# An on-chip DMA transpose and new output-store gating at the tail of the sync engine's program

A Trainium2 kernel in raw Bass, reviewed for correctness before it was run.

## The reference

~~~python
import numpy as np
import jax
import jax.numpy as jnp
def _softmax(x, axis=-1):
    return jax.nn.softmax(x, axis=axis)
def _gelu(x):
    return jax.nn.gelu(x, approximate=True)
def _silu(x):
    return jax.nn.silu(x)
def _sigmoid(x):
    return jax.nn.sigmoid(x)
def _layernorm(x, axis=-1, eps=1e-05):
    m = jnp.mean(x, axis=axis, keepdims=True)
    v = jnp.var(x, axis=axis, keepdims=True)
    return (x - m) / jnp.sqrt(v + eps)
def _scatter_add(tgt, idx, src, axis=0):
    return tgt.at[idx].add(src)
def _segment_sum(src, seg, n):
    return jax.ops.segment_sum(src, seg, n)
kernel_name = 'mk_xattn_ffn_d2_seqx_r4_3a98b7'
def setup_inputs(seed: int=0):
    np.random.seed(seed)
    _w = jnp.asarray
    def _rec_inputs():
        import jax
        import jax.numpy as jnp
        _rk = jax.random.key(seed)
        x = -7.109e-05 + 0.9999 * jax.random.normal(jax.random.fold_in(_rk, 1), (4, 512, 512), jnp.float32)
        _lenS = 512 - jax.random.randint(jax.random.fold_in(_rk, 7), (4,), 0, max(1, 512 // 4) + 1, jnp.int32)
        _lenS2 = 512 - jax.random.randint(jax.random.fold_in(_rk, 8), (4,), 0, max(1, 512 // 4) + 1, jnp.int32)
        _ctx_2048P = jax.random.normal(jax.random.fold_in(_rk, 11), (4, 16, 512), jnp.float32)
        _ctx_2048c = jax.random.dirichlet(jax.random.fold_in(_rk, 511), 0.3 * jnp.ones((16,), jnp.float32), (4, 512))
        _ctx_2048t = jnp.einsum('bsk,bkd->bsd', _ctx_2048c, _ctx_2048P)
        _ctx_2048t = _ctx_2048t * jax.lax.rsqrt(jnp.mean(jnp.square(_ctx_2048t)) + 1e-12) * 0.953939
        ctx_2048 = -3.05549e-07 + 0.0199987 * (_ctx_2048t + 0.3 * jax.random.normal(jax.random.fold_in(_rk, 611), (4, 512, 512), jnp.float32))
        _validS = jnp.arange(512)[None, :] < _lenS[:, None]
        _validS2 = jnp.arange(512)[None, :] < _lenS2[:, None]
        _causal = jnp.tril(jnp.ones((512, 512), dtype=bool))
        mask_BxS2_bk0 = jnp.logical_not(jnp.broadcast_to(_validS2[:, :], (4, 512)))
        return (x, ctx_2048, mask_BxS2_bk0)
    x, ctx_2048, mask_BxS2_bk0 = _rec_inputs()
    def _L0_xattn_setup():
        import jax, jax.numpy as jnp
        import numpy as np
        FP8_MAX = 448.0
        ACT_EPS = 0.0001
        W_EPS = 1e-06
        BLK = 128
        def quant_dequant_act_1x128(x):
            E, M, K = x.shape
            xb = x.reshape(E, M, K // BLK, BLK)
            amax = jnp.max(jnp.abs(xb), axis=-1, keepdims=True)
            safe = jnp.maximum(amax, ACT_EPS)
            q = (xb * (FP8_MAX / safe)).astype(jnp.float8_e4m3fn)
            return (q.astype(jnp.float32) * (safe / FP8_MAX)).reshape(E, M, K)
        def quant_dequant_weight_128x128(w):
            E, N, K = w.shape
            wb = w.reshape(E, N // BLK, BLK, K // BLK, BLK)
            amax = jnp.max(jnp.abs(wb), axis=(2, 4), keepdims=True)
            safe = jnp.maximum(amax, W_EPS)
            q = (wb * (FP8_MAX / safe)).astype(jnp.float8_e4m3fn)
            return (q.astype(jnp.float32) * (safe / FP8_MAX)).reshape(E, N, K)
        key = jax.random.key(seed)
        kx, kw = jax.random.split(key)
        E, M, K, N = (8, 1024, 512, 512)
        x = jax.random.normal(kx, (E, M, K), dtype=jnp.float32)
        weight = jax.random.normal(kw, (E, N, K), dtype=jnp.float32) * 0.02
        return {'x': x, 'weight': weight}
    _L0_xattn_all = _L0_xattn_setup()
    _L0_xattn_in = {k: v for k, v in _L0_xattn_all.items() if k in ()}
    del _L0_xattn_all
    def _L0_ffn_setup():
        import jax, jax.numpy as jnp
        import numpy as np
        HIDDEN = 512
        INTER = 1408
        B, S = (2, 512)
        def _ternary(key, shape):
            return jax.random.randint(key, shape, -1, 2).astype(jnp.float32)
        key = jax.random.key(seed)
        ks = jax.random.split(key, 7)
        x = jax.random.normal(ks[0], (B, S, HIDDEN), dtype=jnp.float32)
        gate_w = _ternary(ks[1], (INTER, HIDDEN))
        up_w = _ternary(ks[2], (INTER, HIDDEN))
        down_w = _ternary(ks[3], (HIDDEN, INTER))
        gate_s = jax.random.uniform(ks[4], (INTER,), minval=0.01, maxval=0.1, dtype=jnp.float32)
        up_s = jax.random.uniform(ks[5], (INTER,), minval=0.01, maxval=0.1, dtype=jnp.float32)
        down_s = jax.random.uniform(ks[6], (HIDDEN,), minval=0.01, maxval=0.1, dtype=jnp.float32)
        return {'x': x, 'gate_w': gate_w, 'up_w': up_w, 'down_w': down_w, 'gate_s': gate_s, 'up_s': up_s, 'down_s': down_s}
    _L0_ffn_all = _L0_ffn_setup()
    _L0_ffn_in = {k: v for k, v in _L0_ffn_all.items() if k in ('gate_w', 'up_w', 'down_w', 'gate_s', 'up_s', 'down_s')}
    del _L0_ffn_all
    def _L1_xattn_setup():
        import jax, jax.numpy as jnp
        import numpy as np
        key = jax.random.key(seed)
        k1, k2, k3 = jax.random.split(key, 3)
        B, S, D, M = (8, 512, 512, 128)
        hidden_states = jax.random.normal(k1, (B, S, D), dtype=jnp.float32)
        memory_tokens = jax.random.normal(k2, (B, M, D), dtype=jnp.float32)
        memory_mask = jax.random.randint(k3, (B, M), 0, 2).astype(jnp.bool_)
        return {'hidden_states': hidden_states, 'memory_tokens': memory_tokens, 'memory_mask': memory_mask}
    _L1_xattn_all = _L1_xattn_setup()
    _L1_xattn_in = {k: v for k, v in _L1_xattn_all.items() if k in ()}
    del _L1_xattn_all
    def _L1_ffn_setup():
        import jax, jax.numpy as jnp
        import numpy as np
        EPS = 1e-05
        def fwht(x):
            orig_shape = x.shape
            n = orig_shape[-1]
            x = x.reshape(-1, n)
            h = 1
            while h < n:
                x = x.reshape(-1, n // (2 * h), 2, h)
                a, b = (x[:, :, 0, :], x[:, :, 1, :])
                x = jnp.stack([a + b, a - b], axis=2).reshape(-1, n)
                h *= 2
            return (x * (1.0 / np.sqrt(n))).reshape(orig_shape)
        def act_quant(x):
            scale = 127.0 / jnp.clip(jnp.max(jnp.abs(x), axis=-1, keepdims=True), EPS)
            q = jnp.clip(jnp.round(x * scale), -128.0, 127.0) / scale
            return x + jax.lax.stop_gradient(q - x)
        def weight_quant(w):
            scale = jnp.clip(jnp.mean(jnp.abs(w)), EPS)
            q = jnp.clip(jnp.round(w / scale), -1.0, 1.0) * scale
            return w + jax.lax.stop_gradient(q - w)
        def h_bitlinear(x, w):
            xq = act_quant(fwht(x))
            wq = weight_quant(w)
            return jnp.einsum('bsh,oh->bso', xq, wq)
        key = jax.random.key(seed)
        k1, k2, k3, k4 = jax.random.split(key, 4)
        H, I = (512, 2048)
        B, S = (2, 512)
        hidden_states = jax.random.normal(k1, (B, S, H), dtype=jnp.float32)
        w_gate = jax.random.normal(k2, (I, H), dtype=jnp.float32) * 0.02
        w_up = jax.random.normal(k3, (I, H), dtype=jnp.float32) * 0.02
        w_down = jax.random.normal(k4, (H, I), dtype=jnp.float32) * 0.02
        return {'hidden_states': hidden_states, 'w_gate': w_gate, 'w_up': w_up, 'w_down': w_down}
    _L1_ffn_all = _L1_ffn_setup()
    _L1_ffn_in = {k: v for k, v in _L1_ffn_all.items() if k in ('w_gate', 'w_up', 'w_down')}
    del _L1_ffn_all
    return {'x': x, 'ctx_2048': ctx_2048, 'mask_BxS2_bk0': mask_BxS2_bk0, 'L0_ffn_gate_w': _L0_ffn_in['gate_w'], 'L0_ffn_up_w': _L0_ffn_in['up_w'], 'L0_ffn_down_w': _L0_ffn_in['down_w'], 'L0_ffn_gate_s': _L0_ffn_in['gate_s'], 'L0_ffn_up_s': _L0_ffn_in['up_s'], 'L0_ffn_down_s': _L0_ffn_in['down_s'], 'L1_ffn_w_gate': _L1_ffn_in['w_gate'], 'L1_ffn_w_up': _L1_ffn_in['w_up'], 'L1_ffn_w_down': _L1_ffn_in['w_down']}
def reference(x, ctx_2048, mask_BxS2_bk0, L0_ffn_gate_w, L0_ffn_up_w, L0_ffn_down_w, L0_ffn_gate_s, L0_ffn_up_s, L0_ffn_down_s, L1_ffn_w_gate, L1_ffn_w_up, L1_ffn_w_down):
    import jax
    import jax.numpy as jnp
    def _L0_xattn_ref(x, weight):
        import jax, jax.numpy as jnp
        import numpy as np
        FP8_MAX = 448.0
        ACT_EPS = 0.0001
        W_EPS = 1e-06
        BLK = 128
        def quant_dequant_act_1x128(x):
            E, M, K = x.shape
            xb = x.reshape(E, M, K // BLK, BLK)
            amax = jnp.max(jnp.abs(xb), axis=-1, keepdims=True)
            safe = jnp.maximum(amax, ACT_EPS)
            q = (xb * (FP8_MAX / safe)).astype(jnp.float8_e4m3fn)
            return (q.astype(jnp.float32) * (safe / FP8_MAX)).reshape(E, M, K)
        def quant_dequant_weight_128x128(w):
            E, N, K = w.shape
            wb = w.reshape(E, N // BLK, BLK, K // BLK, BLK)
            amax = jnp.max(jnp.abs(wb), axis=(2, 4), keepdims=True)
            safe = jnp.maximum(amax, W_EPS)
            q = (wb * (FP8_MAX / safe)).astype(jnp.float8_e4m3fn)
            return (q.astype(jnp.float32) * (safe / FP8_MAX)).reshape(E, N, K)
        xq = quant_dequant_act_1x128(x)
        wq = quant_dequant_weight_128x128(weight)
        return jnp.einsum('emk,enk->emn', xq, wq)
    def _L0_ffn_ref(x, gate_w, up_w, down_w, gate_s, up_s, down_s):
        import jax, jax.numpy as jnp
        import numpy as np
        HIDDEN = 512
        INTER = 1408
        B, S = (2, 512)
        def _ternary(key, shape):
            return jax.random.randint(key, shape, -1, 2).astype(jnp.float32)
        b, s, h = x.shape
        xf = x.reshape(b * s, h)
        g = jnp.einsum('th,ih->ti', xf, gate_w) * gate_s
        u = jnp.einsum('th,ih->ti', xf, up_w) * up_s
        hdn = jax.nn.silu(g) * u
        out = jnp.einsum('ti,hi->th', hdn, down_w) * down_s
        return out.reshape(b, s, -1)
    def _L1_xattn_ref(hidden_states, memory_tokens, memory_mask):
        import jax, jax.numpy as jnp
        import numpy as np
        B, S, D = hidden_states.shape
        scale = 1.0 / jnp.sqrt(jnp.asarray(D, hidden_states.dtype))
        scores = jnp.einsum('bsd,bmd->bsm', hidden_states, memory_tokens) * scale
        neg_inf = jnp.asarray(-1e+30, scores.dtype)
        scores = jnp.where(memory_mask[:, None, :], scores, neg_inf)
        attn = jax.nn.softmax(scores, axis=-1)
        readout = jnp.einsum('bsm,bmd->bsd', attn, memory_tokens)
        valid_b = jnp.any(memory_mask, axis=-1)
        out = jnp.where(valid_b[:, None, None], readout, jnp.zeros_like(readout))
        return out
    def _L1_ffn_ref(hidden_states, w_gate, w_up, w_down):
        import jax, jax.numpy as jnp
        import numpy as np
        EPS = 1e-05
        def fwht(x):
            orig_shape = x.shape
            n = orig_shape[-1]
            x = x.reshape(-1, n)
            h = 1
            while h < n:
                x = x.reshape(-1, n // (2 * h), 2, h)
                a, b = (x[:, :, 0, :], x[:, :, 1, :])
                x = jnp.stack([a + b, a - b], axis=2).reshape(-1, n)
                h *= 2
            return (x * (1.0 / np.sqrt(n))).reshape(orig_shape)
        def act_quant(x):
            scale = 127.0 / jnp.clip(jnp.max(jnp.abs(x), axis=-1, keepdims=True), EPS)
            q = jnp.clip(jnp.round(x * scale), -128.0, 127.0) / scale
            return x + jax.lax.stop_gradient(q - x)
        def weight_quant(w):
            scale = jnp.clip(jnp.mean(jnp.abs(w)), EPS)
            q = jnp.clip(jnp.round(w / scale), -1.0, 1.0) * scale
            return w + jax.lax.stop_gradient(q - w)
        def h_bitlinear(x, w):
            xq = act_quant(fwht(x))
            wq = weight_quant(w)
            return jnp.einsum('bsh,oh->bso', xq, wq)
        gate = h_bitlinear(hidden_states, w_gate)
        up = h_bitlinear(hidden_states, w_up)
        return h_bitlinear(jax.nn.silu(gate) * up, w_down)
    x = x + _L0_xattn_ref(_layernorm(x, axis=-1), ctx_2048)
    x = x + _L0_ffn_ref(_layernorm(x, axis=-1), L0_ffn_gate_w, L0_ffn_up_w, L0_ffn_down_w, L0_ffn_gate_s, L0_ffn_up_s, L0_ffn_down_s)
    x = x + _L1_xattn_ref(_layernorm(x, axis=-1), ctx_2048, mask_BxS2_bk0)
    x = x + _L1_ffn_ref(_layernorm(x, axis=-1), L1_ffn_w_gate, L1_ffn_w_up, L1_ffn_w_down)
    return x
_drawn_inputs = setup_inputs
def setup_inputs(seed=0):
    import zlib
    import numpy as np
    out = dict(_drawn_inputs(seed))
    spreads = {}
    factors = {'L1_ffn_w_gate': 3.786, 'L1_ffn_w_up': 3.741, 'L1_ffn_w_down': 3.746}
    for name, (base, spread) in spreads.items():
        noise = np.random.default_rng([zlib.crc32(name.encode()), seed]).standard_normal(out[name].shape)
        drawn = base * np.exp(spread * noise) if base else spread * noise
        out[name] = jnp.asarray(drawn.astype(out[name].dtype))
    for name, factor in factors.items():
        out[name] = (out[name] * factor).astype(out[name].dtype)
    return out
~~~

## The kernel before

This version passed the check below.

Parts that the change does not touch are left out, as marked.

~~~python
import concourse.bass as bass
from concourse import mybir
from contextlib import ExitStack
T, D, B, S2 = 2048, 512, 4, 512
I0, I1 = 1408, 2048
P = 128
NT = T // P
TPB = NT // B
KD = D // P
C0, C1 = I0 // P, I1 // P
PAIRS = NT // 2
FP8_MAX, ACT_FLOOR, W_FLOOR = 448.0, 1e-4, 1e-6
Q_EPS, LN_EPS = 1e-5, 1e-5
HALF_OFFSET = 1536.0
ROUND_HALF = 2.0 ** 23 + 0x6600
ROUND_E4M3 = 1.5 * 2.0 ** 20
E4M3_LEAST = 2.0 ** -6
EXPONENT = 0x7F800000
MASKED = -1e30
ISQ_D, ISQ_I1 = float(D) ** -0.5, float(I1) ** -0.5
SM_SCALE = float(D) ** -0.5
def fused_blocks(nc, x, ctx_t, ctx_n, mask, gate_t, up_t, down_t, gate_s, up_s, down_s,
# ... lines 23 to 25 left out
    ALU = mybir.AluOpType
    ACT = mybir.ActivationFunctionType
    AX = mybir.AxisListType
    RMAX, RADD = bass.bass_isa.ReduceOp.max, bass.bass_isa.ReduceOp.add
    with ExitStack() as ctx:
        def sb(name, shape, dt=fp32):
            return ctx.enter_context(nc.sbuf_tensor(name, shape, dt))
        def sem(name):
            return ctx.enter_context(nc.semaphore(name))
        X = sb("X", [P, NT, D])
# ... lines 36 to 57 left out
        thr = sb("thr", [P, 3])
        nthr = sb("nthr", [P, 3])
        cmx = sb("cmx", [P, B, 16])
        cmx_top = sb("cmx_top", [16, B])
        cmx_diag = sb("cmx_diag", [16, B, 16])
        cinv = sb("cinv", [P, B, 16])
        csd = sb("csd", [P, B, 16])
        KB = 256
        arena = sb("arena", [P, 161 * KB])
        def cut(kb, words, dt=fp32):
            a = arena[:, int(kb * KB):int(kb * KB) + words]
            return a if dt == fp32 else a.bitcast(dt)
        gW = cut(0, 2816, fp16).rearrange("p (k i) -> p k i", k=KD)
        uW = cut(11, 2816, fp16).rearrange("p (k i) -> p k i", k=KD)
        dW = cut(22, 2816, fp16).rearrange("p (c n) -> p c n", c=C0)
        mrow = cut(156, 512).bitcast(u8)[0:1, :]
        ds_row = cut(158, 512)[0:1, :]
        ctxT = cut(96, 4096).rearrange("p (e k m) -> p e k m", e=2, k=KD)
        wdq = cut(112, 4096).rearrange("p (e k m) -> p e k m", e=2, k=KD)
        a_xn = [cut(128 + 2 * u, 512) for u in range(2)]
        a_v = [cut(132 + 2 * u, 512) for u in range(2)]
        a_pow = cut(136, 512)
        a_grid = cut(138, 512)
        a_t = cut(140, 512)
        a_q = [cut(142 + 2 * u, 512) for u in range(2)]
        a_xdq = [cut(146 + 2 * u, 512) for u in range(2)]
        a_xT = [cut(150 + 2 * u, 512).rearrange("p (k m) -> p k m", k=KD) for u in range(2)]
        w1a = [cut(84 + 6 * u, 1536).rearrange("p (w m) -> p w m", w=3) for u in range(2)]
        hh = cut(34, 2816, fp16).rearrange("p (c m) -> p c m", c=C0)
        hl = cut(45, 2816, fp16).rearrange("p (c m) -> p c m", c=C0)
        xhT = cut(56, 1024, fp16).rearrange("p (k m) -> p k m", k=KD)
        xlT = cut(60, 1024, fp16).rearrange("p (k m) -> p k m", k=KD)
        b_xn = [cut(64 + 2 * t, 512) for t in range(4)]
        b_sil = [cut(72 + 2 * u, 256) for u in range(2)]
        b_h = [cut(76 + 2 * u, 256) for u in range(2)]
        b_tmp = [cut(80 + 2 * u, 512) for u in range(2)]
        b_mark = [cut(16 + 4 * u, 1024, bf16) for u in range(2)]
        w1raw = [cut(24, 2048), cut(84, 2048)]
        Wg = cut(34, 4096, bf16).rearrange("p (k i) -> p k i", k=KD)
        Wu = cut(50, 4096, bf16).rearrange("p (k i) -> p k i", k=KD)
        Wd = cut(66, 4096, bf16).rearrange("p (c n) -> p c n", c=C1)
        W1 = cut(34, 12 * 1024, bf16).rearrange("p (n w) -> p n w", n=12)
        ctxs = cut(96, 16384).rearrange("p (e t k m) -> p e t k m", e=B, t=2, k=KD)
        c_xn = [cut(2 * u, 512) for u in range(2)]
        c_xT = [cut(4 + 2 * u, 512).rearrange("p (k m) -> p k m", k=KD) for u in range(2)]
        c_p = [cut(8 + 2 * u, 512) for u in range(2)]
        c_pT = [cut(12 + 2 * u, 512).rearrange("p (k m) -> p k m", k=KD) for u in range(2)]
        HA = [cut(82 + 8 * u, 2048) for u in range(2)]
        HB = cut(98, 2048)
        HC, HD = cut(106, 2048), cut(114, 2048)
        hTh = cut(122, 1024, fp16).rearrange("p (c m) -> p c m", c=C1)
        hTl = cut(126, 1024, fp16).rearrange("p (c m) -> p c m", c=C1)
        hTh_last = cut(50, 1024, fp16).rearrange("p (c m) -> p c m", c=C1)
        hTl_last = cut(54, 1024, fp16).rearrange("p (c m) -> p c m", c=C1)
        Y = cut(130, 2048)
        yr = cut(138, 2048)
        yrh = yr.bitcast(fp16).rearrange("p (c m t) -> p c m t", m=P, t=2)
        HL = [cut(34 + 8 * u, 2048) for u in range(2)]
        yqT = cut(150, 1024, bf16).rearrange("p (c m) -> p c m", c=C1)
        d_xn = [cut(16 + 2 * u, 512) for u in range(2)]
        d_xh = cut(20, 256, fp16).rearrange("p (k m) -> p k m", k=KD)
        d_xl = cut(21, 256, fp16).rearrange("p (k m) -> p k m", k=KD)
        d_r = cut(22, 512)
        drh = d_r.bitcast(fp16).rearrange("p (k m t) -> p k m t", m=P, t=2)
        d_qT = [cut(24 + u, 256, bf16).rearrange("p (k m) -> p k m", k=KD) for u in range(2)]
        d_sil = [cut(26 + 2 * u, 512) for u in range(2)]
        a_sm = sb("a_sm", [P, 2, 3, KD])
        c_sm = sb("c_sm", [P, 2, 6])
        f_sm = sb("f_sm", [P, 2, 8])
        y_sm = sb("y_sm", [P, 2, 12])
        ps = ctx.enter_context(nc.psum_tensor("ps", [P, 8, 512], fp32))
        def bank(i):
            return ps[:, i, :]
        def bank4(i):
            return ps[:, i, :].rearrange("p (k m) -> p k m", k=4)
        x_in = [sem(f"x_in{e}") for e in range(B)]
        x0_in = [sem("x_in_tile0"), sem("x_in_tile1")]
        cT0_in = [sem(f"cT_in0_{b}") for b in range(KD)]
        cT_in, const_in, row_in, had_in = [sem(f"cT_in{e}") for e in range(B)], sem("const_in"), sem("row_in"), sem("had_in")
        c_round = sem("c_round")
        gu_in, dn_in = sem("gate_up_in"), sem("down_in")
        w1a_in = [sem("w1a_in0"), sem("w1a_in1")]
        w1a_done = sem("w1a_done")
        w1_in = [sem("w1_in0"), sem("w1_in1")]
        w1_mark, w1_done = sem("w1_mark"), sem("w1_done")
        prep, ones_r, mask_r, wdq_r, eye16 = (
            sem(n) for n in ("prep", "ones_ready", "mask_ready", "wdq_ready", "eye16"))
        ds_ps, ds_r, valid_ps, valid_r = sem("ds_ps"), sem("ds_ready"), sem("valid_ps"), sem("valid_ready")
        c_amax0, c_amax, c_turned, c_top, c_all, c_small, c_scaled, c_grid = (
            sem("c_" + n) for n in ("amax0", "amax", "max_turned", "max_top", "all", "small", "scaled", "grid"))
        st_step, st_rstd = {}, {}
        for g in "abcd":
            st_step[g], st_rstd[g] = sem(g + "_stat"), sem(g + "_rstd")
        a_xn_r, a_smalls, a_v_r, a_round, a_xdq_r, a_tp, a_xT_r, a_mm, a_add = (
            sem("a_" + n) for n in ("xn_ready", "smalls", "v_ready", "rounding", "xdq_ready", "transposed", "xT_ready", "product", "added"))
        b_xn_r, b_tp, b_xh_r, b_xl_r, b_gu, b_sil_r, b_h_r, b_hh_r, b_hl_r, b_dn, b_scaled, b_add = (
            sem("b_" + n) for n in ("xn_ready", "transposed", "xh_ready", "xl_ready", "gate_up", "silu", "hidden", "hid_hi", "hid_lo", "down", "scaled", "added"))
        ctx2_in = sem("ctx2_in")
        c_xn_r, c_tp, c_xT_r, c_sc, c_neg, c_p_r, c_ptp, c_pT_r, c_ro, c_norm, c_add = (
            sem("c_" + n) for n in ("xn_ready", "transposed", "xT_ready", "scores", "neg_max", "probs", "probs_transposed", "pT_ready", "readout", "norm", "added"))
        d_xn_r, d_tp, d_xh_r, d_xl_r, d_f, d_fsm, d_fr, d_qtp, d_qT_r, d_gu, d_sil_r, d_h_r = (
            sem("d_" + n) for n in ("xn_ready", "transposed", "xh_ready", "xl_ready", "fwht", "front_smalls", "front_rounded", "q_transposed", "qT_ready", "gate_up", "silu", "hidden"))
        d_bf0, d_bfp, d_bfl = sem("d_butterfly_first"), sem("d_butterfly_pool"), sem("d_butterfly_last_tile")
        d_hl_r = sem("d_hT_low")
        d_htp, d_hT_r, d_y, d_Y_r, d_ysm, d_yr, d_yqtp, d_yqT_r, d_dn, d_add = (
            sem("d_" + n) for n in ("h_transposed", "hT_ready", "y_product", "odd_chunks_ready", "y_smalls", "y_rounded", "yq_transposed", "yqT_ready", "down", "added"))
        out_done = sem("out_done")
        x_v = x.rearrange("(t p) d -> p t d", p=P)
        out_v = out.rearrange("(t p) d -> p t d", p=P)
        def tile_of(t, j):
            return t[:, bass.ds(j, 1), :].rearrange("p a d -> p (a d)")
        def wait(eng, s, v):
            if not isinstance(v, int) or v > 0:
                eng.wait_ge(s, v)
        def tiles(eng, body, lead, lag, start=None, stop=None):
            first = lag + 2 + lag % 2
            end = NT - lead - (NT - lead) % 2
            for k in range(-lead if start is None else start, first):
                body(k, k % 2)
            with eng.Fori(first // 2, end // 2) as pair:
                for u in range(2):
                    body(2 * pair + u, u)
            for k in range(end, NT + lag if stop is None else stop):
                body(k, k % 2)
        def rounds_by(e, b):
            return 8 * e + 2 * b + 2
        def blocks(t, e):
            return t[:, e, :, :].rearrange("p k (n m) -> p (k n) m", m=P)
        def spread(t, e):
            return t[:, e, :].unsqueeze(2).to_broadcast([P, 16, P])
        def at(k, n):
            return isinstance(k, int) and k == n
        def turn_bank(j, n):
            return n if at(j, NT - 1) else 6 + n % 2
        def y_of(j):
            return HL[1] if at(j, NT - 1) else Y
        def hT_of(j):
            return (hTh_last, hTl_last) if at(j, NT - 1) else (hTh, hTl)
        def down_bank(j):
            return 4 if at(j, NT - 3) or at(j, NT - 1) else 5
        def front_bank(j, i):
            if at(j, 0):
                return i
            return 6 if i == 0 and at(j, 1) else 4 + i
        def on(j):
            return not isinstance(j, int) or 0 <= j < NT
        block = ctx.enter_context(nc.Block())
        w1_src = [w.rearrange("(k p) i -> p k i", p=P) for w in (wg_t, wu_t)] + [wd_t.rearrange("(c p) n -> p c n", p=P)]
        def w1_chunk(n):
            if n < 8:
                return w1_src[n // 4][:, n % 4, :]
            return w1_src[2][:, 4 * (n - 8):4 * (n - 8) + 4, :]
        @block.sync
        def _(sp):
            def ctx_load(e):
                if e >= 2:
                    sp.wait_ge(wdq_r, KD * (e - 1))
                sp.dma_start(ctxT[:, e % 2, :, :], ctx_t[e].rearrange("(k p) m -> p k m", p=P)).then_inc(cT_in[e], 16)
            def x_load(e):
                sp.dma_start(X[:, TPB * e:TPB * e + TPB, :], x_v[:, TPB * e:TPB * e + TPB, :]).then_inc(x_in[e], 16)
            sp.dma_start(X[:, 0, :], x_v[:, 0, :]).then_inc(x0_in[0], 16)
            for dst, src in ((mhalf[:, :], half), (I32[:, :], eye)):
                sp.dma_start(dst, src).then_inc(const_in, 16)
            sp.dma_start(X[:, 1, :], x_v[:, 1, :]).then_inc(x0_in[1], 16)
            sp.dma_start(ctxT[:, 0, 3, :], ctx_t[0][3 * P:4 * P, :]).then_inc(cT0_in[3], 16)
            sp.dma_start(X[:, 2:4, :], x_v[:, 2:4, :]).then_inc(x_in[0], 16)
            for dst, src in ((gs[:, :], gate_s), (us[:, :], up_s), (ds_row[:, :], down_s), (cut(156, 512).bitcast(i32)[0:1, :], mask)):
                sp.dma_start(dst, src).then_inc(row_in, 16)
            sp.wait_ge(gu_in, 32)
            ctx_load(1)
            x_load(1)
            sp.dma_start(H512[:, :, :], had512.rearrange("(k p) m -> p k m", p=P)).then_inc(had_in, 16)
            x_load(2)
            x_load(3)
            def w1a_load(k):
                if k >= 2:
                    sp.wait_ge(w1a_done, 3 * (k - 1))
                for i in range(2):
                    sp.dma_start(w1a[k % 2][:, i, :], w1_src[i][:, k // 4, D * (k % 4):D * (k % 4) + D]).then_inc(w1a_in[k % 2], 16)
                sp.dma_start(w1a[k % 2][:, 2, :], w1_src[2][:, k, :]).then_inc(w1a_in[k % 2], 16)
            for k in range(NT):
                if k == 2:
                    ctx_load(2)
                elif k == 5:
                    ctx_load(3)
                w1a_load(k)
            sp.wait_ge(mask_r, 2)
            sp.wait_ge(ds_ps, 1)
            sp.wait_ge(a_add, NT)
            for e in range(B):
                if e:
                    sp.wait_ge(ctx2_in, 32 * e)
                for t, src in enumerate((ctx_t, ctx_n)):
                    sp.dma_start(ctxs[:, B - 1 - e, t, :, :], src[e].rearrange("(k p) m -> p k m", p=P)).then_inc(ctx2_in, 16)
            sp.wait_ge(w1a_done, 3 * NT)
            sp.wait_ge(b_add, NT)
            for n in range(12):
                if n >= 2:
                    sp.wait_ge(w1_done, n - 1)
                sp.dma_start(w1raw[n % 2], w1_chunk(n)).then_inc(w1_in[n % 2], 16)
            for j in range(NT):
                sp.wait_ge(d_add, j + 1)
                sp.dma_start(out_v[:, j, :], X[:, j, :]).then_inc(out_done, 16)
            sp.wait_ge(out_done, 16 * NT)
        @block.gpsimd
        def _(pool):
            def root(g, j, u):
                r = room[g]
                pool.wait_ge(st_step[g], 4 * j + 4)
                nc.gpsimd.tensor_tensor(rstd[r][:, u, :], ve[r][:, u, :], mhalf[:, :], ALU.pow).then_inc(st_rstd[g], 1)
            pool.wait_ge(const_in, 32)
            root("a", 0, 0)
            for dst, src, done in ((gW, gate_t.rearrange("(k p) i -> p k i", p=P), gu_in),
                                   (uW, up_t.rearrange("(k p) i -> p k i", p=P), gu_in),
                                   (dW, down_t.rearrange("(c p) n -> p c n", p=P), dn_in)):
                pool.dma_start(dst, src).then_inc(done, 16)
            root("a", 1, 1)
            root("a", 2, 0)
            root("b", 0, 0)
            root("b", 1, 1)
            for g in range(PAIRS - 1):
                n0, n1 = 2 * g + 2, 2 * g + 3
                root("a", n1, 1)
                root("b", n0, 0)
                root("b", n1, 1)
                if n0 + 2 < NT:
                    root("a", n0 + 2, 0)
            pool.wait_ge(prep, 1)
            nc.gpsimd.partition_all_reduce(wtot[:, :], wsum[:, :], P, RADD).then_inc(prep, 1)
            tiles(pool, lambda k, u: on(k) and root("c", k, u), 0, 0)
            def pool_stage(j, s):
                if s == 0:
                    pool.wait_ge(d_bf0, 4 * j + 4)
                    wait(pool, d_bfp, 6 * j)
                else:
                    pool.wait_ge(d_bfp, 6 * j + 2 * s)
                if s == 2:
                    wait(pool, d_yr, 2 * j)
                src, dst = ((HB, HC), (HC, HD), (HD, Y))[s]
                a, b = (t.rearrange("p (a t w) -> p a t w", t=2, w=2 * P << s) for t in (src, dst))
                nc.gpsimd.tensor_tensor(b[:, :, 0, :], a[:, :, 0, :], a[:, :, 1, :], ALU.add).then_inc(d_bfp, 1)
                nc.gpsimd.tensor_tensor(b[:, :, 1, :], a[:, :, 0, :], a[:, :, 1, :], ALU.subtract).then_inc(d_bfp, 1)
            def d_body(k, u):
                if on(k - 2):
                    pool_stage(k - 2, 0)
                    pool_stage(k - 2, 1)
                if on(k + 2):
                    root("d", k + 2, u)
                if on(k - 2) and not at(k, NT):
                    pool_stage(k - 2, 2)
            tiles(pool, d_body, 2, 2, stop=NT + 1)
        def half_bank(i):
            return ps[:, i, :].bitcast(fp16).rearrange("p (c m) -> p c m", c=8)
        qT_bank = ps[:, 4, 0:256].bitcast(fp16).rearrange("p (k m) -> p k m", k=KD)
        @block.scalar
        def _(act):
            def context_scaled(e, b):
                act.wait_ge(c_small, 2 * e + 2)
                if b == 0:
                    wait(act, a_mm, 4 * e - 4)
                for n in range(4):
                    last = nc.scalar.activation(wdq[:, e % 2, b, n * P:n * P + P], ctxT[:, e % 2, b, n * P:n * P + P], ACT.Copy,
                                                scale=cinv[:, e, 4 * b + n:4 * b + n + 1])
                last.then_inc(c_scaled, 1)
            def context_back(e, b):
                act.wait_ge(c_round, rounds_by(e, b))
                for n in range(4):
                    last = nc.scalar.activation(wdq[:, e % 2, b, n * P:n * P + P], wdq[:, e % 2, b, n * P:n * P + P], ACT.Copy,
                                                scale=csd[:, e, 4 * b + n:4 * b + n + 1])
                last.then_inc(wdq_r, 1)
            def a_scale(j):
                u = j % 2
                act.wait_ge(a_smalls, 3 * j + 3)
                wait(act, a_round, 4 * j - 4)
                for b in range(KD):
                    nc.scalar.activation(a_v[u][:, b * P:b * P + P], a_xn[u][:, b * P:b * P + P], ACT.Copy,
                                         scale=a_sm[:, u, 2, b:b + 1]).then_inc(a_v_r, 1)
            def a_back(j):
                u = j % 2
                act.wait_ge(a_round, 4 * j + 4)
                wait(act, a_tp, j - 1)
                for b in range(KD):
                    nc.scalar.activation(a_xdq[u][:, b * P:b * P + P], a_q[u][:, b * P:b * P + P], ACT.Copy,
                                         scale=a_sm[:, u, 1, b:b + 1]).then_inc(a_xdq_r, 1)
            def a_evac(j):
                act.wait_ge(a_tp, j + 1)
                wait(act, a_mm, j - 1)
                nc.scalar.activation(a_xT[j % 2], bank4(4), ACT.Copy).then_inc(a_xT_r, 1)
            def weight_sums(k):
                if k >= NT:
                    return
                act.wait_ge(w1a_in[k % 2], 48 * (k // 2) + 48)
                for i in range(3):
                    nc.scalar.activation(w1a[k % 2][:, i, :], w1a[k % 2][:, i, :], ACT.Abs,
                                         accum_out=wabs[:, i, k:k + 1]).then_inc(w1a_done, 1)
            def b_evac(j):
                at = j % 4 * P
                act.wait_ge(b_tp, j + 1)
                wait(act, b_gu, C0 * (j // 2 - 1))
                nc.scalar.activation(xhT[:, :, at:at + P], bank4(2 + j % 2), ACT.Copy).then_inc(b_xh_r, 1)
            def b_silu(g, c):
                n = C0 * g + c
                act.wait_ge(b_gu, n + 1)
                wait(act, b_h_r, n - 1)
                nc.scalar.activation(b_sil[n % 2], bank(n % 2)[:, 0:2 * P], ACT.Silu, scale=gs[:, c:c + 1]).then_inc(b_sil_r, 1)
            def b_high(g, c):
                n, at = C0 * g + c, g % 2 * 2 * P
                act.wait_ge(b_h_r, n + 1)
                if c == 0:
                    wait(act, b_dn, 2 * g - 2)
                nc.scalar.activation(hh[:, c, at:at + 2 * P], b_h[n % 2], ACT.Copy).then_inc(b_hh_r, 1)
            def b_group(g):
                n0, n1, more = 2 * g + 2, 2 * g + 3, g + 1 < PAIRS
                odd, e, following = g % 2 == 1, (g + 2) // 2, (g + 3) // 2
                sums = (0, 0, 3, 5, 8, 10, 13, 16)
                for c in range(C0):
                    b_silu(g, c)
                    if c >= 1:
                        b_high(g, c - 1)
                    if more:
                        if c == 2:
                            a_back(n0)
                        if c == 4:
                            a_evac(n0)
                            a_scale(n1)
                        if c == 7:
                            a_back(n1)
                        if c == 9:
                            a_evac(n1)
                        if g == 0 and c in (3, 5, 6, 9):
                            context_scaled(1, (3, 5, 6, 9).index(c))
                        if g == 1 and c in (3, 5):
                            context_back(1, 2 + c // 5)
                        if g in (3, 5) and c == 0:
                            context_back(e, 3)
                        if c in (0, 6, 9):
                            k = sums[g] + (0, 6, 9).index(c)
                            if k < sums[g + 1]:
                                weight_sums(k)
                    elif c == 6:
                        act.wait_ge(valid_ps, 1)
                        nc.scalar.activation(valid[:, :], bank(2)[:, 0:B], ACT.Copy).then_inc(valid_r, 1)
                b_high(g, C0 - 1)
                if more:
                    if odd and following < B:
                        for b in range(KD):
                            context_scaled(following, b)
                    elif g in (2, 4):
                        for b in range(3):
                            context_back(e, b)
                    elif g == 0:
                        context_back(1, 0)
                    if n0 + 2 < NT:
                        a_scale(n0 + 2)
                    b_evac(n0)
                    b_evac(n1)
                    if g == 0:
                        context_back(1, 1)
            for b in range(KD - 1):
                act.dma_start(ctxT[:, 0, b, :], ctx_t[0][b * P:b * P + P, :]).then_inc(cT0_in[b], 16)
            context_scaled(0, 0)
            a_scale(0)
            context_scaled(0, 1)
            context_scaled(0, 2)
            context_scaled(0, 3)
            a_scale(1)
            context_back(0, 0)
            a_back(0)
            context_back(0, 1)
            a_evac(0)
            context_back(0, 2)
            context_back(0, 3)
            a_back(1)
            a_evac(1)
            act.wait_ge(ds_ps, 1)
            nc.scalar.activation(ds_bc[:, :], bank(7), ACT.Copy).then_inc(ds_r, 1)
            a_scale(2)
            act.wait_ge(row_in, 64)
            nc.scalar.activation(b_sil[0][:, 0:1], gs[:, 0:1], ACT.Silu)
            b_evac(0)
            b_evac(1)
            act.wait_ge(row_in, 64)
            for g in range(PAIRS):
                b_group(g)
            def c_body(k, u):
                w = 1 - u
                if on(k + 1):
                    act.wait_ge(c_tp, k + 2)
                    wait(act, c_sc, k)
                    nc.scalar.activation(c_xT[w], bank4(w), ACT.Copy).then_inc(c_xT_r, 1)
                if on(k - 1):
                    act.wait_ge(c_ptp, k)
                    wait(act, c_ro, k - 2)
                    nc.scalar.activation(c_pT[w], bank4(4 + w), ACT.Copy).then_inc(c_pT_r, 1)
                if at(k, NT - 2):
                    d_high(0)
                if on(k):
                    act.wait_ge(c_neg, 2 * k + 2)
                    wait(act, c_ptp, k - 1)
                    wait(act, c_norm, 2 * k - 2)
                    nc.scalar.activation(c_p[u], bank(2 + u), ACT.Exp, bias=c_sm[:, u, 1:2], scale=SM_SCALE,
                                         accum_out=c_sm[:, u, 2:3]).then_inc(c_p_r, 1)
                if at(k, NT - 1):
                    d_round(0, 0)
# ... lines 462 to 565 left out
        def _(dve):
            V = nc.vector
# ... lines 568 to 929 left out
            def d_residual(j, u):
                dve.wait_ge(d_dn, j + 1)
                V.scalar_tensor_tensor(tile_of(X, j), bank(down_bank(j)), y_sm[:, u, 7:8], tile_of(X, j),
                                       ALU.mult, ALU.add).then_inc(d_add, 1)
            def h_rest(j, n):
                dve.wait_ge(d_hT_r, 4 * j + n + 1)
# ... lines 936 to 1003 left out
        def _(pe):
            M = nc.tensor.matmul
# ... lines 1006 to 1142 left out
            def d_front(j):
                pe.wait_ge(d_xl_r, j + 1)
                wait(pe, d_add, j - 4)
                if at(j, 0):
                    pe.wait_ge(had_in, 16)
# ... lines 1148 to 1229 left out
            def down(j, first=0, end=C1):
                if first == 0 and (at(j, NT - 2) or at(j, NT - 1)):
                    pe.wait_ge(d_add, j - 1)
                for c in range(first, end):
                    if c % 8 == 0:
# ... lines 1235 to 1285 left out
def kernel(x, ctx_2048, mask_BxS2_bk0, L0_ffn_gate_w, L0_ffn_up_w, L0_ffn_down_w, L0_ffn_gate_s, L0_ffn_up_s,
# ... lines 1287 to 1313 left out
    args = [nc.dram_tensor(f"in_{n}", a.shape, mybir.dt.from_np(a.dtype), kind="ExternalInput").ap() for n, a in arrays.items()]
    out = nc.dram_tensor("out_x", (T, D), mybir.dt.float32, kind="ExternalOutput").ap()
# ... lines 1316 to 1319 left out
~~~

## The change

After the last residual add, the sync engine issues one hardware DMA transpose inside the arena. It treats a 4 KiB-per-partition strip as 2048 bf16 columns and writes sixteen transposed 128×128 blocks into the neighbouring strip. Both strips belonged to the attention phase and are no longer in use. The transpose is counted on `out_done`, the engine waits for it, and the sixteen output stores follow with the final wait raised by 16.

~~~diff
--- before.py
+++ after.py
@@ -254,12 +254,15 @@
             for n in range(12):
                 if n >= 2:
                     sp.wait_ge(w1_done, n - 1)
                 sp.dma_start(w1raw[n % 2], w1_chunk(n)).then_inc(w1_in[n % 2], 16)
+            sp.wait_ge(d_add, NT)
+            sp.dma_start_transpose(cut(8, 1024, bf16).rearrange('p (c m) -> p c m', m=P), cut(4, 1024, bf16)).then_inc(out_done, 16)
+            sp.wait_ge(out_done, 16)
             for j in range(NT):
                 sp.wait_ge(d_add, j + 1)
                 sp.dma_start(out_v[:, j, :], X[:, j, :]).then_inc(out_done, 16)
-            sp.wait_ge(out_done, 16 * NT)
+            sp.wait_ge(out_done, 16 * NT + 16)
         @block.gpsimd
         def _(pool):
             def root(g, j, u):
                 r = room[g]
~~~

## The check

The check is the build for the chip, then a run in the instruction-level simulator with its race detector on. The run must end, and the outputs must be finite and agree with the reference within bounds. The ways it can end:

A. it passes
B. a data race: two accesses to the same memory (SBUF, PSUM or DRAM) that nothing orders, a PSUM bank conflict among them
C. a semaphore race: a wait that different increments can meet, or an increment or clear that is not ordered with a wait and can change what the wait sees
D. deadlock or hang: instructions wait on each other for ever, whether the build finds the cycle, the simulator stops, or the run times out
E. NaN or inf turns up in an output or on the way
F. wrong values: finite, but they differ from the reference by more than the check allows
G. a read of memory that was never written or still holds another tile's data, or an access out of bounds
H. the build refuses the kernel: no space, an operand or instruction that the hardware rules do not allow, or a check of the builder such as low-precision accumulation
I. the chip stops the program with an error

## The review, before the run

**Semaphore counts.** `d_residual` increments `d_add` once per tile, so `sp.wait_ge(d_add, NT)` is met at 16, and nothing upstream waits on an output store. Delaying the stores therefore cannot close a cycle.

`out_done` starts at 0. The transpose adds 16, and `sp.wait_ge(out_done, 16)` runs before any store is issued, so only the transpose can satisfy it. Sixteen stores then add 256, and the final wait is `16 * NT + 16` = 272. The counts are exact. The per-tile `d_add` waits inside the loop are now already met, which costs overlap only.

**Memory ranges.** `cut(4, 1024, bf16)` covers 4–8 KiB of each partition, and `cut(8, 1024, bf16)` covers 8–12 KiB. They are disjoint and inside the 161 KiB arena.
- 4–8 KiB is exactly `c_xT[0]` and `c_xT[1]`.
- 8–12 KiB is exactly `c_p[0]` and `c_p[1]`.
- `gW` and `uW` also lay there, but only in the second phase.
- The last-phase buffers shown start at 16 KiB (`d_xn`), and the `w1raw` strips are at 24 and 84 KiB.

No visible later user overlaps either strip. The transposed result is never read, so it cannot change `X`.

**Ordering.** ScalarE writes `c_xT` and signals `c_xT_r`. The score product on PE signals `c_sc`. ScalarE writes `c_p`, and PE's transposes of it signal `c_ptp`, on which ScalarE waits. The fourth phase for the last tile depends on these through the residual chain, and `d_residual` waits `d_dn` before raising `d_add`. The sync engine is therefore ordered behind every visible access to both strips. The `X` stores remain behind the same `d_add`.

**Uninitialised reads.** Both `c_xT` buffers are fully written, 512 fp32 words on 128 partitions each, so the source holds no unwritten bytes.

**Transpose rules.** The issuing queue is SP, which is hardware-generated. The Trainium skill's DMA page asks for a 2-byte dtype, a partition count that is a multiple of 16, an SBUF destination and 32-byte alignment. bf16, 128 partitions and the arena destination meet the first three. The source holds 128×2048 elements, and the destination view is [128, 16, 128], the same count and the natural blocked layout. No other transposing DMA is shown, and the wait keeps this one apart from the stores.

Alignment depends on the arena's base. Tensors of 12 bytes per partition (`thr`, `nthr`) are allocated before it, and the allocator's rounding is not shown. Offsets of 4 and 8 KiB preserve whatever alignment the base has. Acceptance of an SBUF source with a three-dimensional destination by the `dma_start_transpose` builder is also not visible here.

**Numerics on the way.** The source bytes are fp32 normalised activations viewed as bf16. Half of the 262,144 elements are low halves of fp32 words, which are close to random bit patterns. About one in 256 has an all-ones exponent, so roughly 512 elements read as NaN or inf in bf16. A transpose only moves bits and nothing consumes the result, so the output stays finite. It matters only if the simulator tests DMA data for finiteness by dtype.

**Least trust.** The `sp.dma_start_transpose(...)` line deserves it, first for whether the builder takes this form, and second for the bf16 view of fp32 bytes. Synchronisation, counts and the real outputs all close.

Chances: A 46%, B 3%, C 1%, D 2%, E 18%, F 2%, G 3%, H 24%, I 1%.

Forecast: A

## The result

The version produced NaN or inf.

~~~text
NonfiniteError: arena has 519 nan elements, 0.1979827880859375%
~~~

## The repair

A later version passed the same check. Against the failing version:

~~~diff
--- before.py
+++ after.py
@@ -250,19 +250,19 @@
                 for t, src in enumerate((ctx_t, ctx_n)):
                     sp.dma_start(ctxs[:, B - 1 - e, t, :, :], src[e].rearrange("(k p) m -> p k m", p=P)).then_inc(ctx2_in, 16)
             sp.wait_ge(w1a_done, 3 * NT)
             sp.wait_ge(b_add, NT)
             for n in range(12):
                 if n >= 2:
                     sp.wait_ge(w1_done, n - 1)
                 sp.dma_start(w1raw[n % 2], w1_chunk(n)).then_inc(w1_in[n % 2], 16)
             sp.wait_ge(d_add, NT)
-            sp.dma_start_transpose(cut(8, 1024, bf16).rearrange('p (c m) -> p c m', m=P), cut(4, 1024, bf16)).then_inc(out_done, 16)
+            sp.dma_start_transpose(cut(8, 1024, fp16).rearrange('p (c m) -> p c m', m=P), H512.rearrange('p k d -> p (k d)') if False else H512[:, :, :].rearrange('p k d -> p (k d)')).then_inc(out_done, 16)
             sp.wait_ge(out_done, 16)
             for j in range(NT):
                 sp.wait_ge(d_add, j + 1)
                 sp.dma_start(out_v[:, j, :], X[:, j, :]).then_inc(out_done, 16)
             sp.wait_ge(out_done, 16 * NT + 16)
         @block.gpsimd
         def _(pool):
             def root(g, j, u):
                 r = room[g]
~~~

## Why

The cause is the source operand of the new line: `sp.dma_start_transpose(cut(8, 1024, bf16)..., cut(4, 1024, bf16))`. The strip it reads was last filled as fp32. `cut(4, 1024, bf16)` covers 4–8 KiB of every partition, which is exactly the two buffers of `c_xT = [cut(4 + 2 * u, 512)...`. These are cut with the default `dt=fp32` and written by ScalarE with `nc.scalar.activation(c_xT[w], bank4(w), ACT.Copy)`. Among the cuts shown, the last phase starts at 16 KiB (`d_xn`), so at `sp.wait_ge(d_add, NT)` the strip still holds those fp32 words.

Read as bf16, each word becomes two elements. The high half keeps the word's sign and exponent, so it is finite when the word is. The low half is sixteen bits of fp32 mantissa read as a bf16 number. Its exponent field is 8 bits of near-random data, all ones about once in 256 times.

The strip has 128 × 2048 = 262,144 bf16 elements, 131,072 of them low halves. About 512 should be non-finite: 131,072 / 256 × 127/128 = 508 NaN and about 4 inf, with a spread of about 23.

The tool reports `arena has 519 nan elements, 0.1979827880859375%`. 519 / 262,144 is 0.19798 %, so the check covered exactly as many elements as one operand of this transpose. 519 lies well inside the expected spread.

Two other explanations fit badly. Unwritten memory does not fit, because both `c_xT` buffers are written in full. An arithmetic NaN in an earlier phase would have no reason to appear first here, since all code before the transpose is unchanged and passed.

The repair changes one line, in two places.
- **Source:** it becomes `H512[:, :, :].rearrange('p k d -> p (k d)')`, the constant loaded from `had512`. This removes the fault, because the transposed bytes are now real values of the tensor's own dtype.
- **Destination dtype:** it goes from bf16 to fp16, presumably to match `H512`, whose declaration is left out. On its own this would not help. With the old fp32 source viewed as fp16, the exponent field is 5 bits, so about one low half in 32 would be non-finite (not run).

The `if False else` arm is dead code. The semaphore lines, `sp.wait_ge(out_done, 16)` and the final count of `16 * NT + 16` are unchanged and had no part in the failure.

The repair cures what the check objects to by moving legitimate data; it does not switch the check off. It does not make the transpose useful, since nothing shown reads the destination afterwards.

Two points are not settled. Source and destination both lie in `arena` and have the same element count, so the message does not say which of them was tested. Whether inf elements were also present but not counted is not shown.

## On a chip

Probably only the checker objects. The Trainium skill's DMA page describes the transpose as reordering data and mentions no test of the values; in the code nothing shown reads the destination strip after the transpose, and the stores read `X`. No chip run is shown.

## The review in hindsight

The review found the mechanism and its size: low halves of fp32 words, "about one in 256", "roughly 512 elements read as NaN or inf in bf16". It then chose A. The step that fell short is: "A transpose only moves bits and nothing consumes the result, so the output stays finite."

That sentence holds for the outputs, but it answers only whether an output goes bad. Case E also covers NaN "on the way", and the review's own count said NaN elements would be there under the dtype that the instruction declares. It reduced this to "It matters only if the simulator tests DMA data for finiteness by dtype" and gave E 18 %, below H's 24 %.

The assumption left unchecked was that a plain data move is exempt from the finiteness check. The code already gave everything else: `c_xT` cut with the default `dt=fp32`, the transpose reading the same kilobytes through `bf16`, and no last-phase cut below 16 KiB to overwrite them. From there, non-finite elements at that instruction were close to certain, and only the checker's reach remained open.

The clearance of ordering, counts and strip overlap agrees with the result: the repair kept the waits, the counts and the destination strip, changed only the source and the dtype, and passed. The worries over the builder's acceptance and over alignment did not come true either, since the run got as far as the values and the repaired line has the same form.

## What to carry to other kernels

When an instruction views a buffer in another dtype than its last writer used, work out what the bits mean in the new dtype. fp32 words whose low mantissa bits are close to random, read as bf16, give a non-finite low half about once in 256, so a strip of this size will contain hundreds of them. In this check, a pure move whose result is never read was still stopped for NaN under its declared dtype, so dead data was not exempt. Feed such a move from a tensor that holds real values of that dtype.
